# Score ring cut from five to four buffers, and a start-up block of fp16 merge-network instructions on the vector engine

A Trainium2 kernel in raw Bass, reviewed for correctness before it was run.

## The reference

~~~python
import numpy as np
import jax
import jax.numpy as jnp
def _softmax(x, axis=-1):
    return jax.nn.softmax(x, axis=axis)
def _gelu(x):
    return jax.nn.gelu(x, approximate=True)
def _silu(x):
    return jax.nn.silu(x)
def _sigmoid(x):
    return jax.nn.sigmoid(x)
def _layernorm(x, axis=-1, eps=1e-05):
    m = jnp.mean(x, axis=axis, keepdims=True)
    v = jnp.var(x, axis=axis, keepdims=True)
    return (x - m) / jnp.sqrt(v + eps)
def _scatter_add(tgt, idx, src, axis=0):
    return tgt.at[idx].add(src)
def _segment_sum(src, seg, n):
    return jax.ops.segment_sum(src, seg, n)
kernel_name = 'mk_sandwich_d2_jaxref_r8_ad9cd8'
def setup_inputs(seed: int=0):
    np.random.seed(seed)
    _w = jnp.asarray
    def _L0_attn_setup():
        import jax, jax.numpy as jnp
        import numpy as np
        B, S, E, H = (4, 512, 128, 16)
        D = E // H
        def _phi(x):
            return jax.nn.elu(x) + 1.0
        key = jax.random.key(seed)
        k1, k2, k3 = jax.random.split(key, 3)
        x = jax.random.normal(k1, (B, S, E), dtype=jnp.float32)
        W_qkv = jax.random.normal(k2, (E, 3 * E), dtype=jnp.float32) * E ** (-0.5)
        b_qkv = jnp.zeros((3 * E,), dtype=jnp.float32)
        W_proj = jax.random.normal(k3, (E, E), dtype=jnp.float32) * E ** (-0.5)
        b_proj = jnp.zeros((E,), dtype=jnp.float32)
        return {'x': x, 'W_qkv': W_qkv, 'b_qkv': b_qkv, 'W_proj': W_proj, 'b_proj': b_proj}
    _L0_attn_in = _L0_attn_setup()
    def _L0_ffn_setup():
        import jax, jax.numpy as jnp
        import numpy as np
        B, S, D_MODEL, D_FF, E, R, TOP_K = (4, 256, 128, 512, 8, 16, 2)
        key = jax.random.key(seed)
        ks = jax.random.split(key, 9)
        sd = 1.0 / np.sqrt(D_MODEL)
        return {'hidden_states': jax.random.normal(ks[0], (B, S, D_MODEL), jnp.float32), 'wi': jax.random.normal(ks[1], (D_FF, D_MODEL), jnp.float32) * sd, 'bi': jax.random.normal(ks[2], (D_FF,), jnp.float32) * 0.01, 'wo': jax.random.normal(ks[3], (D_MODEL, D_FF), jnp.float32) * (1.0 / np.sqrt(D_FF)), 'bo': jax.random.normal(ks[4], (D_MODEL,), jnp.float32) * 0.01, 'lora_A': jax.random.normal(ks[5], (E, R, D_MODEL), jnp.float32) * sd, 'lora_B': jax.random.normal(ks[6], (E, D_FF, R), jnp.float32) * 0.02, 'gate_w': jax.random.normal(ks[7], (E, D_MODEL), jnp.float32) * sd, 'gate_b': jax.random.normal(ks[8], (E,), jnp.float32) * 0.01}
    _L0_ffn_in = _L0_ffn_setup()
    def _L1_attn_setup():
        import jax, jax.numpy as jnp
        import numpy as np
        B, N, DIM = (2, 256, 128)
        H, DH = (16, 64)
        M = 16
        K = 64
        SCALE = DH ** (-0.5)
        NEG_INF = -jnp.inf
        key = jax.random.key(seed)
        ks = jax.random.split(key, 9)
        s = 0.02
        return {'x': jax.random.normal(ks[0], (B, N, DIM), jnp.float32), 'Wq': jax.random.normal(ks[1], (DIM, H * DH), jnp.float32) * s, 'Wkv': jax.random.normal(ks[2], (DIM, 2 * H * DH), jnp.float32) * s, 'Wo': jax.random.normal(ks[3], (H * DH, DIM), jnp.float32) * s, 'bo': jnp.zeros((DIM,), jnp.float32), 'pre_proj': jax.random.normal(ks[4], (H, H), jnp.float32), 'post_proj': jax.random.normal(ks[5], (H, H), jnp.float32), 'mem_k': jax.random.normal(ks[6], (H, M, DH), jnp.float32), 'mem_v': jax.random.normal(ks[7], (H, M, DH), jnp.float32)}
    _L1_attn_in = _L1_attn_setup()
    def _L1_ffn_setup():
        import jax, jax.numpy as jnp
        import numpy as np
        H = 128
        I = 256
        E = 8
        B, S = (2, 512)
        EPS = 1e-05
        INIT = 0.02
        def _layernorm(x, w, b):
            mu = jnp.mean(x, axis=-1, keepdims=True)
            var = jnp.mean(jnp.square(x - mu), axis=-1, keepdims=True)
            return (x - mu) * jax.lax.rsqrt(var + EPS) * w + b
        key = jax.random.key(seed)
        ks = jax.random.split(key, 9)
        return {'hidden_states': jax.random.normal(ks[0], (B, S, H), jnp.float32), 'ln_w': jnp.ones((H,), jnp.float32), 'ln_b': jnp.zeros((H,), jnp.float32), 'router_w': jax.random.normal(ks[1], (H, E), jnp.float32) * INIT, 'gate_w': jax.random.normal(ks[2], (E, H, I), jnp.float32) * INIT, 'up_w': jax.random.normal(ks[3], (E, H, I), jnp.float32) * INIT, 'down_w': jax.random.normal(ks[4], (E, I, H), jnp.float32) * INIT, 'sh_gate': jax.random.normal(ks[5], (H, I), jnp.float32) * INIT, 'sh_up': jax.random.normal(ks[6], (H, I), jnp.float32) * INIT, 'sh_down': jax.random.normal(ks[7], (I, H), jnp.float32) * INIT}
    _L1_ffn_in = _L1_ffn_setup()
    _d = {'L0_attn_x': _L0_attn_in['x'], 'L0_attn_W_qkv': _L0_attn_in['W_qkv'], 'L0_attn_b_qkv': _L0_attn_in['b_qkv'], 'L0_attn_W_proj': _L0_attn_in['W_proj'], 'L0_attn_b_proj': _L0_attn_in['b_proj'], 'L0_ffn_wi': _L0_ffn_in['wi'], 'L0_ffn_bi': _L0_ffn_in['bi'], 'L0_ffn_wo': _L0_ffn_in['wo'], 'L0_ffn_bo': _L0_ffn_in['bo'], 'L0_ffn_lora_A': _L0_ffn_in['lora_A'], 'L0_ffn_lora_B': _L0_ffn_in['lora_B'], 'L0_ffn_gate_w': _L0_ffn_in['gate_w'], 'L0_ffn_gate_b': _L0_ffn_in['gate_b'], 'L1_attn_Wq': _L1_attn_in['Wq'], 'L1_attn_Wkv': _L1_attn_in['Wkv'], 'L1_attn_Wo': _L1_attn_in['Wo'], 'L1_attn_bo': _L1_attn_in['bo'], 'L1_attn_pre_proj': _L1_attn_in['pre_proj'], 'L1_attn_post_proj': _L1_attn_in['post_proj'], 'L1_attn_mem_k': _L1_attn_in['mem_k'], 'L1_attn_mem_v': _L1_attn_in['mem_v'], 'L1_ffn_ln_w': _L1_ffn_in['ln_w'], 'L1_ffn_ln_b': _L1_ffn_in['ln_b'], 'L1_ffn_router_w': _L1_ffn_in['router_w'], 'L1_ffn_gate_w': _L1_ffn_in['gate_w'], 'L1_ffn_up_w': _L1_ffn_in['up_w'], 'L1_ffn_down_w': _L1_ffn_in['down_w'], 'L1_ffn_sh_gate': _L1_ffn_in['sh_gate'], 'L1_ffn_sh_up': _L1_ffn_in['sh_up'], 'L1_ffn_sh_down': _L1_ffn_in['sh_down']}
    _x0 = _d['L0_attn_x']
    _d['L0_attn_x'] = jax.random.normal(jax.random.fold_in(jax.random.key(seed), 1), (1, 2048, 128), dtype=_x0.dtype)
    del _x0
    return _d
def reference(L0_attn_x, L0_attn_W_qkv, L0_attn_b_qkv, L0_attn_W_proj, L0_attn_b_proj, L0_ffn_wi, L0_ffn_bi, L0_ffn_wo, L0_ffn_bo, L0_ffn_lora_A, L0_ffn_lora_B, L0_ffn_gate_w, L0_ffn_gate_b, L1_attn_Wq, L1_attn_Wkv, L1_attn_Wo, L1_attn_bo, L1_attn_pre_proj, L1_attn_post_proj, L1_attn_mem_k, L1_attn_mem_v, L1_ffn_ln_w, L1_ffn_ln_b, L1_ffn_router_w, L1_ffn_gate_w, L1_ffn_up_w, L1_ffn_down_w, L1_ffn_sh_gate, L1_ffn_sh_up, L1_ffn_sh_down):
    def _L0_attn_ref(x, W_qkv, b_qkv, W_proj, b_proj):
        import jax, jax.numpy as jnp
        import numpy as np
        B, S, E, H = (4, 512, 128, 16)
        D = E // H
        def _phi(x):
            return jax.nn.elu(x) + 1.0
        b, s, _ = x.shape
        qkv = (x @ W_qkv + b_qkv).reshape(b, s, 3, H, D)
        q, k, v = (qkv[:, :, 0], qkv[:, :, 1], qkv[:, :, 2])
        pq, pk = (_phi(q), _phi(k))
        kv = jnp.einsum('bshd,bshm->bhmd', pk, v)
        z = 1.0 / (jnp.einsum('bshd,bhd->bsh', pq, pk.sum(axis=1)) + 1e-06)
        attn = jnp.einsum('bshd,bhmd,bsh->bshm', pq, kv, z)
        attn = attn.reshape(b, s, H * D)
        _proj = attn @ W_proj + b_proj
        return attn
    def _L0_ffn_ref(hidden_states, wi, bi, wo, bo, lora_A, lora_B, gate_w, gate_b):
        import jax, jax.numpy as jnp
        import numpy as np
        B, S, D_MODEL, D_FF, E, R, TOP_K = (4, 256, 128, 512, 8, 16, 2)
        logits = jnp.einsum('bsd,ed->bse', hidden_states, gate_w) + gate_b
        scores = jax.nn.softmax(logits, axis=-1)
        top_v, top_i = jax.lax.top_k(scores, TOP_K)
        val_sum = top_v.sum(axis=-1)
        out = jnp.zeros_like(hidden_states)
        for e in range(E):
            count = (top_i == e).sum(axis=-1).astype(hidden_states.dtype)
            gate = count * val_sum
            inter = jnp.einsum('bsd,fd->bsf', hidden_states, wi) + bi + jnp.einsum('bsr,fr->bsf', jnp.einsum('bsd,rd->bsr', hidden_states, lora_A[e]), lora_B[e])
            h = jax.nn.relu(inter)
            expert_out = jnp.einsum('bsf,df->bsd', h, wo) + bo
            out = out + gate[..., None] * expert_out
        return out
    def _L1_attn_ref(x, Wq, Wkv, Wo, bo, pre_proj, post_proj, mem_k, mem_v):
        import jax, jax.numpy as jnp
        import numpy as np
        B, N, DIM = (2, 256, 128)
        H, DH = (16, 64)
        M = 16
        K = 64
        SCALE = DH ** (-0.5)
        NEG_INF = -jnp.inf
        b, n, _ = x.shape
        q = (x @ Wq).reshape(b, n, H, DH).transpose(0, 2, 1, 3)
        kv = x @ Wkv
        k, v = jnp.split(kv, 2, axis=-1)
        k = k.reshape(b, n, H, DH).transpose(0, 2, 1, 3)
        v = v.reshape(b, n, H, DH).transpose(0, 2, 1, 3)
        k = jnp.concatenate([jnp.broadcast_to(mem_k, (b, H, M, DH)), k], axis=2)
        v = jnp.concatenate([jnp.broadcast_to(mem_v, (b, H, M, DH)), v], axis=2)
        j = n + M
        dots = jnp.einsum('bhid,bhjd->bhij', q, k) * SCALE
        dots = jnp.einsum('bhij,hk->bkij', dots, pre_proj)
        causal = jnp.triu(jnp.ones((n, j), bool), j - n + 1)
        dots = jnp.where(causal, NEG_INF, dots)
        topk_vals = jax.lax.top_k(dots, K)[0]
        thresh = topk_vals[..., -1:]
        dots = jnp.where(dots < thresh, NEG_INF, dots)
        attn = jax.nn.softmax(dots, axis=-1)
        out = jnp.einsum('bhij,bhjd->bhid', attn, v)
        out = out.transpose(0, 2, 1, 3).reshape(b, n, H * DH)
        return out @ Wo + bo
    def _L1_ffn_ref(hidden_states, ln_w, ln_b, router_w, gate_w, up_w, down_w, sh_gate, sh_up, sh_down):
        import jax, jax.numpy as jnp
        import numpy as np
        H = 128
        I = 256
        E = 8
        B, S = (2, 512)
        EPS = 1e-05
        INIT = 0.02
        def _layernorm(x, w, b):
            mu = jnp.mean(x, axis=-1, keepdims=True)
            var = jnp.mean(jnp.square(x - mu), axis=-1, keepdims=True)
            return (x - mu) * jax.lax.rsqrt(var + EPS) * w + b
        b, s, h = hidden_states.shape
        normed = _layernorm(hidden_states, ln_w, ln_b)
        xf = normed.reshape(-1, h)
        logits = xf @ router_w
        top_idx = jnp.argmax(logits, axis=-1)
        top_score = jax.nn.sigmoid(jnp.max(logits, axis=-1))
        def body(acc, ew):
            g, u, d, e = ew
            w = jnp.where(top_idx == e, top_score, 0.0)[:, None]
            xe = xf * w
            hmid = jax.nn.silu(xe @ g) * (xe @ u)
            return (acc + hmid @ d, None)
        routed, _ = jax.lax.scan(body, jnp.zeros_like(xf), (gate_w, up_w, down_w, jnp.arange(E)))
        shared = jax.nn.silu(xf @ sh_gate) * (xf @ sh_up) @ sh_down
        moe_out = (routed + shared).reshape(b, s, h)
        return hidden_states + moe_out
    x = L0_attn_x
    x = x + _layernorm(_L0_attn_ref(_layernorm(x, axis=-1), L0_attn_W_qkv, L0_attn_b_qkv, L0_attn_W_proj, L0_attn_b_proj), axis=-1)
    x = x + _layernorm(_L0_ffn_ref(_layernorm(x, axis=-1), L0_ffn_wi, L0_ffn_bi, L0_ffn_wo, L0_ffn_bo, L0_ffn_lora_A, L0_ffn_lora_B, L0_ffn_gate_w, L0_ffn_gate_b), axis=-1)
    x = x + _layernorm(_L1_attn_ref(_layernorm(x, axis=-1), L1_attn_Wq, L1_attn_Wkv, L1_attn_Wo, L1_attn_bo, L1_attn_pre_proj, L1_attn_post_proj, L1_attn_mem_k, L1_attn_mem_v), axis=-1)
    x = x + _layernorm(_L1_ffn_ref(_layernorm(x, axis=-1), L1_ffn_ln_w, L1_ffn_ln_b, L1_ffn_router_w, L1_ffn_gate_w, L1_ffn_up_w, L1_ffn_down_w, L1_ffn_sh_gate, L1_ffn_sh_up, L1_ffn_sh_down), axis=-1)
    return x
_drawn_inputs = setup_inputs
def setup_inputs(seed=0):
    import zlib
    import numpy as np
    out = dict(_drawn_inputs(seed))
    spreads = {'L0_attn_b_qkv': (0.0, 0.1),
     'L0_attn_b_proj': (0.0, 0.1),
     'L1_attn_bo': (0.0, 0.1),
     'L1_ffn_ln_w': (1.0, 0.6),
     'L1_ffn_ln_b': (0.0, 0.8)}
    factors = {'L0_ffn_bi': 7.699,
     'L0_ffn_bo': 5.639,
     'L0_ffn_gate_b': 26.596,
     'L1_ffn_router_w': 8.0,
     'L1_ffn_gate_w': 8.0,
     'L1_ffn_up_w': 8.0,
     'L1_ffn_down_w': 8.0,
     'L1_ffn_sh_gate': 8.0,
     'L1_ffn_sh_up': 8.0,
     'L1_ffn_sh_down': 8.0}
    for name, (base, spread) in spreads.items():
        noise = np.random.default_rng([zlib.crc32(name.encode()), seed]).standard_normal(out[name].shape)
        drawn = base * np.exp(spread * noise) if base else spread * noise
        out[name] = jnp.asarray(drawn.astype(out[name].dtype))
    for name, factor in factors.items():
        out[name] = (out[name] * factor).astype(out[name].dtype)
    return out
~~~

## The kernel before

This version passed the check below.

Parts that the change does not touch are left out, as marked.

~~~python
from contextlib import ExitStack
import concourse.bass as bass
from concourse import mybir
ALU = mybir.AluOpType
ACT = mybir.ActivationFunctionType
AX = mybir.AxisListType
F32 = mybir.dt.float32
P = 128
TOK = 2048
NT = TOK // P
E0 = 8
FF = 512
H1, DH, MEM, TOPK = 16, 64, 16, 64
INNER = H1 * DH
UNITS = NT * H1
WIDE = MEM + TOK
FI = 256
EPS = 1e-5
LOW = 2.0 ** -30
NS, NA = 5, 4
SC = 1024
BIG_ = 2.0 ** 90
NEAR = 2.0 ** -22
FIRST_FAST = H1
CH = 16
HALF = 2.0 ** 23
CUT = 56
_INS = ['L0_attn_x', 'L0_attn_W_qkv', 'L0_attn_b_qkv', 'L0_ffn_wi', 'L0_ffn_bi', 'L0_ffn_wo', 'L0_ffn_bo',
        'L0_ffn_lora_A', 'L0_ffn_lora_B', 'L0_ffn_gate_w', 'L0_ffn_gate_b', 'L1_attn_Wq', 'L1_attn_Wkv', 'L1_attn_Wo',
        'L1_attn_bo', 'L1_attn_pre_proj', 'L1_attn_mem_k', 'L1_attn_mem_v', 'L1_ffn_ln_w', 'L1_ffn_ln_b',
        'L1_ffn_router_w', 'L1_ffn_gate_w', 'L1_ffn_up_w', 'L1_ffn_down_w', 'L1_ffn_sh_gate', 'L1_ffn_sh_up',
        'L1_ffn_sh_down']
def wide(t):
    return MEM + P * (t + 1)
def slots(t):
    return -(-wide(t) // SC)
class Fills:
    def __init__(self):
        self.names, self.engine = [], []
    def add(self, name, engine):
        self.names.append(name)
        self.engine.append(engine)
    def index(self, name):
        return self.names.index(name)
    def drained(self, n):
        return self.engine[:n + 1].count(self.engine[n])
def plan_fills():
    f = Fills()
    for b in range(4):
        f.add(("h", 0, b), "act")
    for b in range(8):
        f.add(("kv", b), "act")
    for b in range(4):
        f.add(("q", b), "dve")
    f.add("kvsum", "dve")
    for b in range(8):
        f.add(("att", b), "dve")
    for n in ("wi", "wo", "loraB", "loraA_gate"):
        f.add(n, "act")
    for b in range(4):
        f.add(("h", 1, b), "act")
    f.add("logit0", "dve")
    for b in range(4):
        f.add(("lowrank", b), "dve")
    for k in range(2):
        for b in range(4):
            f.add(("pick", k, b), "act")
    for b in range(4):
        for n in range(8):
            f.add(("mid", b, n), "act")
        f.add(("ffn0", b), "dve")
    for b in range(4):
        f.add(("wqk", b), "act")
    f.add("memk", "act")
    f.add("memscore", "act")
    for g in range(4):
        f.add(("G", g), "act")
    for b in range(4):
        f.add(("h", 2, b), "act")
    for t in range(NT):
        for b in range(2):
            f.add(("v", t, b), "act")
    return f
def plan_ffn1():
    f = Fills()
    for b in range(4):
        f.add(("xf", b), "act")
    f.add("logit1", "dve")
    for b in range(4):
        f.add(("xs", b), "act")
    def up(n):
        for i in range(2):
            f.add(("g", *divmod(n, 4), i), "act")
            f.add(("u", *divmod(n, 4), i), "dve")
    up(0)
    for n in range(4 * (E0 + 1)):
        if n + 1 < 4 * (E0 + 1):
            up(n + 1)
        f.add(("d", *divmod(n, 4)), "dve")
    return f
def build(nc, out, x, Wqkv, bqkv, wi, bi, wo, bo0, loraA, loraB, gate_w, gate_b, Wq, Wkv, Wo, bo1, pre, mem_k, mem_v,
          ln_w, ln_b, router_w, gw1, uw1, dw1, shg, shu, shd):
    fills, ffills = plan_fills(), plan_ffn1()
    with ExitStack() as ctx:
        def sb(name, shape, dt=F32):
            return ctx.enter_context(nc.sbuf_tensor(name, shape, dt))
        def sem(name):
            return ctx.enter_context(nc.semaphore(name))
        Xw = sb("Xw", [P, WIDE])
        X = Xw[:, 0:TOK].rearrange("p (t c) -> p t c", t=NT)
        Y = sb("Y", [P, NT, P])
        hT = sb("hT", [P, TOK])
        BIG = sb("BIG", [P, NT * INNER])
        SA = sb("SA", [P, (NS + NA - 1) * WIDE])
        G = sb("G", [P, H1, P])
        Mk = sb("Mk", [P, H1 * MEM])
        qT = sb("qT", [P, H1, P])
        PT = sb("PT", [P, 4, 512])
        Wo_sb = sb("Wo_sb", [P, 8, P])
        mvd = sb("mvd", [P, 2, 512])
        Pm = sb("Pm", [P, H1, MEM])
        PmT = sb("PmT", [P, 2, P])
        O = sb("O", [P, INNER])
        OT = sb("OT", [P, 8, P])
        m8 = sb("m8", [P, 2, 8, 8])
        cand = sb("cand", [P, 2, CH, 8])
        r8 = sb("r8", [P, 2, H1, 8])
        one8 = sb("one8", [P, 8])
        place = sb("place", [P, 8])
        cutb = sb("cutb", [P, 2, H1])
        cutt = sb("cutt", [P, 2])
        cnt = sb("cnt", [P, 2, H1])
        idx = sb("idx", [P, 2, H1])
        thr = sb("thr", [P, 2])
        thrb = sb("thrb", [P, 4])
        tie = sb("tie", [P, 1])
        doubt = sb("doubt", [32, 4])
        doubts = sb("doubts", [32, 2, 32])
        flag = sb("flag", [1, 1], mybir.dt.int32)
        negm = sb("negm", [P, 4])
        den = sb("den", [P, 2, H1])
        rden = sb("rden", [P, 2, H1])
        tz = SA[:, 12000:12512]
        tb = sb("tb", [P, 16], mybir.dt.bfloat16)
        s_tz = ctx.enter_context(nc.semaphore("s_tz"))
        ident = sb("ident", [P, P])
        cmask = sb("cmask", [P, P])
        onerow = sb("onerow", [1, P])
        tworow = sb("tworow", [1, P])
        rank8 = sb("rank8", [P, NT, E0])
        rows = sb("rows", [1, 256 + E0 + P + P])
        bcol = sb("bcol", [P, 1 + 4])
        st6 = sb("st6", [P, NT, 6])
        mv = sb("mv", [P, NT, 2])
        std = sb("std", [P, NT])
        rstd = sb("rstd", [P, NT])
        sm = sb("sm", [P, 8, NT])
        rt = sb("rt", [P, 4, NT, E0])
        rw_sb = sb("rw_sb", [P, E0])
        gwT = sb("gwT", [P, E0])
        w0 = BIG[:, 12288:16384]
        Wqkv_sb = w0[:, 0:384]
        wiT = w0[:, 384:896]
        woT = w0[:, 896:1408].rearrange("p (f d) -> p f d", f=4)
        lAT = w0[:, 1408:1536]
        lBT = w0[:, 1536:2048]
        kvm = w0[:, 2048:2192]
        ksum = w0[:, 2192:2193]
        bdm = w0[:, 2304:2304 + P]
        kvr = BIG[:, 0:NT * 257].rearrange("p (t c) -> p t c", t=NT)
        pqT = BIG[:, 4112:4112 + TOK]
        pickT = BIG[:, 0:2 * TOK].rearrange("p (k c) -> p k c", k=2)
        mid = BIG[:, 4096:4096 + 8192].rearrange("p (r n c) -> p r n c", r=2, n=8)
        V = BIG[:, :].rearrange("p (t c) -> p t c", t=NT)
        T1 = SA[:, 0:2048]
        T2 = SA[:, 2048:4096]
        pick = SA[:, 0:4096].rearrange("p (k t c) -> p k t c", k=2, t=NT)
        wstage = SA[:, 4096:4096 + 1792]
        wi_r = wstage[:, 0:512].rearrange("p (f c) -> p f c", f=4)
        wo_r = wstage[:, 512:1024]
        lB_r = wstage[:, 1024:1536].rearrange("p (f e r) -> p f e r", f=4, e=E0)
        lA_r = wstage[:, 1536:1664]
        gw_r = wstage[0:E0, 1664:1792]
        Wq_r = SA[:, 6144:7168]
        Wk_r = SA[:, 7168:8192]
        mk_r = SA[0:MEM, 8192:9216]
        Wv_sb = SA[:, 9216:10240]
        pre_b = SA[:, 10240:10368].rearrange("p (c k) -> p c k", c=8)
        WqT = SA[:, 4096:5120].rearrange("p (c n) -> p c n", c=8)
        WkT = SA[:, 5120:6144].rearrange("p (c n) -> p c n", c=8)
        mkT = SA[:, 10368:10496].rearrange("p (c m) -> p c m", c=8)
        mkS = SA[:, 2048:4096].rearrange("p (c k m) -> p c k m", c=8, k=H1)
        S = [SA[:, n * WIDE:(n + 1) * WIDE] for n in range(NS)]
        A = [SA[:, (NS + n) * WIDE:(NS + n + 1) * WIDE] for n in range(NA - 1)] + [Xw[:, :]]
        gw_sb = SA[:, 0:2304].rearrange("p (e i) -> p e i", e=E0 + 1)
        uw_sb = SA[:, 2304:4608].rearrange("p (e i) -> p e i", e=E0 + 1)
        dw_sb = SA[:, 4608:6912].rearrange("p (e i d) -> p e i d", e=E0 + 1, i=2)
        N1 = SA[:, 6912:8960].rearrange("p (t c) -> p t c", t=NT)
        acc = SA[:, 8960:11008].rearrange("p (t c) -> p t c", t=NT)
        xsT = SA[:, 11008:13056]
        lnw = SA[:, 13056:13312].rearrange("p (a c) -> p a c", a=2)
        sg = BIG[:, 0:2048].rearrange("p (r c) -> p r c", r=4)
        hm = BIG[:, 2048:6144].rearrange("p (r i c) -> p r i c", r=4, i=2)
        XS = BIG[:, 6144:8192].rearrange("p (t c) -> p t c", t=NT)
        WkS = BIG[:, 4096:4096 + 8192].rearrange("p (r c k n) -> p r c k n", r=2, c=8, k=4)
        banks = [ctx.enter_context(nc.psum_tensor(f"bank{n}", [P, 2, 512] if n < 4 and n % 2 == 0 else [P, 512], F32))
                 for n in (0, 2, 4, 5, 6, 7)]
        bank = [banks[0][:, 0, :], banks[0][:, 1, :], banks[1][:, 0, :], banks[1][:, 1, :],
                banks[2][:, :], banks[3][:, :], banks[4][:, :], banks[5][:, :]]
        score = [banks[0][:, :, :].rearrange("p a b -> p (a b)"), banks[1][:, :, :].rearrange("p a b -> p (a b)")]
        s_x, s_w0, s_stage, s_wa, s_mv, s_wf, s_ln = (sem(n) for n in
                                                      ("s_x", "s_w0", "s_stage", "s_wa", "s_mv", "s_wf", "s_ln"))
        s_const = sem("s_const")
        s_put, s_got = sem("s_put"), sem("s_got")
# ... lines 215 to 297 left out
        def _(pool):
# ... lines 299 to 322 left out
            for s in range(UNITS + 4):
                if FIRST_FAST <= s - 1 < UNITS:
                    u = s - 1
                    n = wide(u // H1)
                    pool.wait_ge(s_over, u - FIRST_FAST + 1)
                    pool.tensor_tensor(A[u % NA][:, 0:n], S[u % NS][:, 0:n], A[u % NA][:, 0:n], ALU.subtract)\
                        .then_inc(s_below, 1)
                if 2 <= s < UNITS + 2:
# ... lines 331 to 334 left out
                    else:
                        pool.wait_ge(s_lose, u - FIRST_FAST + 1)
                    pool.tensor_tensor(A[u % NA][:, 0:n], S[u % NS][:, 0:n], A[u % NA][:, 0:n], ALU.subtract)\
                        .then_inc(s_min, 1)
                if 3 <= s < UNITS + 3:
                    u = s - 3
                    pool.wait_ge(s_prob, u + 1)
                    if u % 8 == 0 and u >= 16:
                        pool.wait_ge(s_tfill, tbase["m", u // 8 - 2] + 1)
                    pool.tensor_copy(Pm[:, u % H1, :], A[u % NA][:, 0:MEM]).then_inc(s_pm, 1)
        @block.scalar
        def _(act):
            acts = [0]
            def link(ins):
                acts[0] += 1
                ins.then_inc(s_act, 1)
# ... lines 351 to 416 left out
            def scores(u):
                t = u // H1
                if u % H1 == 0:
                    for h in range(2):
                        act.wait_ge(s_qfill, 2 * t + h + 1)
                        act.activation(qT[:, 8 * h:8 * h + 8, :].rearrange("p k n -> p (k n)"), score[h], ACT.Copy)\
                            .then_inc(s_qT, 1)
                if u >= NS:
                    act.wait_ge(s_min, u - NS + 1)
                for c in range(slots(t)):
                    w = min(SC, wide(t) - SC * c)
                    act.wait_ge(s_sfill, sbase[u] + c + 1)
                    act.activation(S[u % NS][:, SC * c:SC * c + w], score[(sbase[u] + c) % 2][:, 0:w], ACT.Copy)\
                        .then_inc(s_sdrain, 1)
            def turned(first, count):
                for n in range(first, first + count):
# ... lines 433 to 435 left out
                    if kind == "p":
                        w = min(512, P * (v // H1 + 1) - 512 * c)
                        k = pcount[n]
                        if k >= 4:
# ... lines 440 to 448 left out
            for s in range(-2, UNITS + 3):
                u = s - 1
                if FIRST_FAST <= u < UNITS:
                    t, h = divmod(u, H1)
                    n = wide(t)
                    act.wait_ge(s_tfill, tbase[u - NA] + -(-((u - NA) // H1 + 1) // 4))
                    act.wait_ge(s_pm, u - NA + 1)
                    act.wait_ge(s_cut, u - FIRST_FAST + 1)
                    act.activation(A[u % NA][:, 0:n], S[u % NS][:, 0:n], ACT.Sign, bias=cutb[:, t % 2, h:h + 1], scale=BIG_,
                                   accum_out=cnt[:, t % 2, h:h + 1]).then_inc(s_cnt, 1)
                    act.wait_ge(s_cnt, u - FIRST_FAST + 1)
                    act.activation(A[u % NA][:, 0:n], S[u % NS][:, 0:n], ACT.Relu, bias=cutb[:, t % 2, h:h + 1], scale=BIG_)\
                        .then_inc(s_over, 1)
                u = s - 2
                if FIRST_FAST <= u < UNITS:
                    n = wide(u // H1)
                    act.wait_ge(s_keep, u + 1)
                    act.activation(A[u % NA][:, 0:n], S[u % NS][:, 0:n], ACT.Relu, bias=thrb[:, u % 4:u % 4 + 1], scale=-BIG_)\
                        .then_inc(s_lose, 1)
                if s + 2 < UNITS:
                    scores(s + 2)
                u = s - 3
                if 0 <= u < UNITS:
                    n = wide(u // H1)
                    act.wait_ge(s_min, u + 1)
                    act.activation(A[u % NA][:, 0:n], A[u % NA][:, 0:n], ACT.Exp, bias=negm[:, u % 4:u % 4 + 1],
                                   scale=1.0 / LOW, accum_out=den[:, u // H1 % 2, u % H1:u % H1 + 1]).then_inc(s_prob, 1)
                    end = tbase[u + 1] if u + 1 < UNITS else len(pieces)
# ... lines 477 to 500 left out
        def _(pe):
# ... lines 502 to 629 left out
            def scores(u):
# ... lines 631 to 641 left out
                for c in range(-(-n // 512)):
                    slot = sbase[u] + c // 2
                    if c % 2 == 0 and slot - 2 >= sbase[u - h]:
                        pe.wait_ge(s_sdrain, slot - 1)
                    a, b = 512 * c, min(512 * c + 512, n)
                    to = score[slot % 2][:, a - SC * (c // 2):b - SC * (c // 2)]
                    d0 = max(a, n - P)
                    masked = d0 < b
                    if c == 0:
# ... lines 651 to 662 left out
            def values(u):
# ... lines 664 to 670 left out
                def turn(c):
                    n = n0 + c
                    if n >= 2:
                        pe.wait_ge(s_tdrain, n - 1)
                    blocks = min(4, t + 1 - 4 * c)
                    for i in range(blocks):
                        j = 4 * c + i
                        last = pe.transpose(bank[4 + n % 2][:, P * i:P * i + P],
                                            A[u % NA][:, MEM + P * j:MEM + P * j + P], ident[:, :])
                    last.then_inc(s_tfill, 1)
                def product(c):
                    n = n0 + c
                    pe.wait_ge(s_tdrain, n + 1)
                    blocks = min(4, t + 1 - 4 * c)
                    for i in range(blocks):
                        j = 4 * c + i
# ... lines 687 to 736 left out
                last.then_inc(s_ffill, 1)
            pe.wait_ge(s_fdrain_a, 4)
            pe.wait_ge(s_ln, 48)
            k = open_ffill("logit1")
            for t in range(NT):
                last = pe.matmul(k[:, E0 * t:E0 * t + E0], hT[:, P * t:P * t + P], rw_sb[:, :], start=True, stop=True)
            last.then_inc(s_ffill, 1)
            pe.wait_ge(s_rows, 5)
            for b in range(4):
                k = open_ffill(("xs", b))
                for i in range(4):
                    last = pe.transpose(k[:, P * i:P * i + P], XS[:, 4 * b + i, :], ident[:, :])
                last.then_inc(s_ffill, 1)
            pe.wait_ge(s_fdrain_a, 8)
            pe.wait_ge(s_wf, 16 * 6)
            def up(n):
                e, b = divmod(n, 4)
                src = (xsT if e < E0 else hT[:, :])[:, 512 * b:512 * b + 512]
                for i in range(2):
                    for kind, w in (("g", gw_sb), ("u", uw_sb)):
                        k = open_ffill((kind, e, b, i))
                        pe.matmul(k, w[:, e, P * i:P * i + P], src, start=True, stop=True).then_inc(s_ffill, 1)
            def down(n):
                e, b = divmod(n, 4)
                pe.wait_ge(s_fdrain_v, ffills.drained(ffills.index(("u", e, b, 1))))
                k = open_ffill(("d", e, b))
                for i in range(4):
                    for c in range(2):
                        last = pe.matmul(k[:, P * i:P * i + P], hm[:, n % 4, c, P * i:P * i + P], dw_sb[:, e, c, :],
                                         start=(c == 0), stop=(c == 1))
                last.then_inc(s_ffill, 1)
            up(0)
            for n in range(4 * (E0 + 1)):
                if n + 1 < 4 * (E0 + 1):
                    up(n + 1)
                down(n)
        @block.vector
        def _(dve):
            done = [0]
            def mark(ins):
                done[0] += 1
                ins.then_inc(s_dve, 1)
            def link(ins):
                mark(ins)
                dve.wait_ge(s_dve, done[0])
            norms = [0]
            def normalize(src, dst):
                norms[0] += 1
                for t in range(NT):
                    mark(dve.bn_stats(st6[:, t, :], src[:, t, :]))
                dve.wait_ge(s_dve, done[0])
                for t in range(NT):
                    mark(dve.bn_aggr(mv[:, t, :], st6[:, t, :]))
                dve.wait_ge(s_dve, done[0])
                dve.tensor_scalar(mv[:, :, 1], mv[:, :, 1], EPS, None, ALU.add).then_inc(s_var, 1)
                dve.wait_ge(s_std, norms[0])
                link(dve.reciprocal(rstd[:, :], std[:, :]))
                for t in range(NT):
                    mark(dve.tensor_scalar(dst[:, t, :], src[:, t, :], mv[:, t, 0:1], rstd[:, t:t + 1],
                                           ALU.subtract, ALU.mult))
                dve.wait_ge(s_dve, done[0])
            def drained(name):
                n = fills.index(name)
                dve.wait_ge(s_fill, n + 1)
                return bank[n % 8]
            def bc(ap, n):
                return ap.unsqueeze(len(ap.shape)).to_broadcast(list(ap.shape) + [n])
            T1r = T1.rearrange("p (t c) -> p t c", t=NT)
            dve.memset(tz[:, :], 0.25).then_inc(s_tz, 1)
            dve.wait_ge(s_tz, 1)
            link(dve.max(tb[:, 0:8], tz[:, 0:128]))
            dve.wait_ge(s_x, 16)
            normalize(X, Y)
            dve.sem_inc(s_rows, 1)
            for b in range(4):
                k = drained(("q", b))
                dve.tensor_scalar(pqT[:, 512 * b:512 * b + 512], k, bcol[:, 0:1], None, ALU.add).then_inc(s_drain_v, 1)
            keys = kvr[:, :, 0:P]
            dve.wait_ge(s_drain_a, fills.drained(fills.index(("kv", 7))))
            dve.tensor_scalar(T1r, keys, 0.0, None, ALU.min).then_inc(s_phi_in, 1)
            dve.wait_ge(s_drain_v, 4)
            dve.tensor_scalar(T2, pqT, 0.0, None, ALU.min).then_inc(s_phi_in, 1)
            dve.wait_ge(s_phi, 1)
            dve.scalar_tensor_tensor(out=keys, in0=keys, scalar=0.0, in1=T1r, op0=ALU.max, op1=ALU.add).then_inc(s_pk, 1)
            dve.wait_ge(s_phi, 2)
            dve.scalar_tensor_tensor(out=pqT, in0=pqT, scalar=0.0, in1=T2, op0=ALU.max, op1=ALU.add).then_inc(s_pq, 1)
            k = drained("kvsum")
            dve.wait_ge(s_const, 3 + 2 * E0 + 3)
            mark(dve.tensor_tensor(kvm[:, 0:P], k[:, 0:P], bdm[:, :], ALU.mult))
            dve.tensor_copy(ksum, k[:, P:P + 1]).then_inc(s_drain_v, 1)
            dve.wait_ge(s_drain_v, 5)
            dve.wait_ge(s_dve, done[0])
            dve.tensor_scalar(kvm[:, P:P + 16], bdm[:, :].rearrange("p (b m) -> p b m", b=16)[:, :, 0], ksum, None,
                              ALU.mult).then_inc(s_kvm, 1)
            for b in range(8):
                k = drained(("att", b)).rearrange("p (t c) -> p t c", t=2)
                d = sm[:, 0:4, :].rearrange("p a t -> p (a t)")[:, 0:32].rearrange("p (t h) -> p t h", t=2)
                link(dve.tensor_scalar(d, k[:, :, P:P + 16], 1e-6, None, ALU.add))
                link(dve.reciprocal(d, d))
                dve.tensor_tensor(Y[:, 2 * b:2 * b + 2, :].rearrange("p t (h m) -> p t h m", h=16),
                                  k[:, :, 0:P].rearrange("p t (h m) -> p t h m", h=16), bc(d, 8), ALU.mult)\
                    .then_inc(s_drain_v, 1)
                dve.wait_ge(s_drain_v, 6 + b)
            normalize(Y, T1r)
            link(dve.tensor_tensor(X[:, :, :], X[:, :, :], T1r, ALU.add))
            normalize(X, Y)
            dve.sem_inc(s_rows, 1)
            k = drained("logit0")
            L, oh1, oh2, tmp = rt[:, 0], rt[:, 1], rt[:, 2], rt[:, 3]
            dve.tensor_copy(L.rearrange("p t e -> p (t e)"), k[:, 0:NT * E0]).then_inc(s_drain_v, 1)
            dve.wait_ge(s_drain_v, fills.drained(fills.index("logit0")))
            link(dve.tensor_reduce(sm[:, 0, :], L, AX.X, ALU.max))
            dve.tensor_tensor(L, L, bc(sm[:, 0, :], E0), ALU.subtract).then_inc(s_logit, 1)
            dve.wait_ge(s_exp, 1)
            link(dve.tensor_reduce(sm[:, 1, :], L, AX.X, ALU.add))
            dve.wait_ge(s_const, 3 + 2 * E0 + 3)
            def first_max(values, best, onehot):
                link(dve.tensor_reduce(best, values, AX.X, ALU.max))
                link(dve.tensor_tensor(tmp, values, bc(best, E0), ALU.is_equal))
                link(dve.tensor_tensor(tmp, tmp, rank8[:, :, :], ALU.mult))
                link(dve.tensor_reduce(sm[:, 7, :], tmp, AX.X, ALU.max))
                link(dve.tensor_tensor(onehot, tmp, bc(sm[:, 7, :], E0), ALU.is_equal))
            first_max(L, sm[:, 2, :], oh1)
            link(dve.scalar_tensor_tensor(out=L, in0=oh1, scalar=-2.0, in1=L, op0=ALU.mult, op1=ALU.add))
            first_max(L, sm[:, 3, :], oh2)
            link(dve.tensor_tensor(sm[:, 2, :], sm[:, 2, :], sm[:, 3, :], ALU.add))
            link(dve.reciprocal(sm[:, 1, :], sm[:, 1, :]))
            link(dve.tensor_tensor(sm[:, 2, :], sm[:, 2, :], sm[:, 1, :], ALU.mult))
            for n in range(2):
                for b in range(4):
                    k = drained(("lowrank", b)).rearrange("p (t e r) -> p t e r", t=4, e=E0)
                    ins = dve.tensor_tensor(pick[:, n, 4 * b:4 * b + 4, :].rearrange("p t (e r) -> p t e r", e=E0), k,
                                            bc((oh1, oh2)[n][:, 4 * b:4 * b + 4, :], MEM), ALU.mult)
                    if n == 1:
                        ins.then_inc(s_drain_v, 1)
                    else:
                        mark(ins)
                dve.wait_ge(s_dve, done[0])
                if n:
                    dve.wait_ge(s_drain_v, fills.drained(fills.index(("lowrank", 3))))
                dve.sem_inc(s_pick, 1)
            for b in range(4):
                k = drained(("ffn0", b))
                for i in range(4):
                    t = 4 * b + i
                    ins = dve.tensor_scalar(Y[:, t, :], k[:, P * i:P * i + P], sm[:, 2, t:t + 1], None, ALU.mult)
                    if i < 3:
                        mark(ins)
                ins.then_inc(s_drain_v, 1)
                if b == 1:
                    dve.wait_ge(s_wa, 16 * 7)
                    link(dve.tensor_scalar(pre_b, pre_b, DH ** -0.5 * LOW, None, ALU.mult))
            dve.wait_ge(s_dve, done[0])
            dve.wait_ge(s_drain_v, fills.drained(fills.index(("ffn0", 3))))
            dve.wait_ge(s_drain_a, fills.drained(fills.index("memk")))
            dve.tensor_tensor(mkS, mkT.unsqueeze(2).to_broadcast([P, 8, H1, MEM]), bc(pre_b, MEM), ALU.mult)\
                .then_inc(s_mkS, 1)
            for g in range(4):
                if g >= 2:
                    dve.wait_ge(s_fill, fills.index(("G", g - 2)) + 1)
                for c in range(8):
                    ins = dve.tensor_tensor(WkS[:, g % 2, c], WkT[:, c, :].unsqueeze(1).to_broadcast([P, 4, P]),
                                            bc(pre_b[:, c, 4 * g:4 * g + 4], P), ALU.mult)
                    if c < 7:
                        mark(ins)
# ... lines 902 to 904 left out
            normalize(Y, T1r)
            link(dve.tensor_tensor(X[:, :, :], X[:, :, :], T1r, ALU.add))
            normalize(X, Y)
            dve.sem_inc(s_rows, 1)
            def direct(u):
                t = u // H1
                n = wide(t)
                s_, a_, m_ = S[u % NS][:, 0:n], A[u % NA][:, 0:n], m8[:, u % 2]
                dve.wait_ge(s_sdrain, sbase[u + 1])
                link(dve.max(m_[:, 0, :], s_))
                if u == NA - 1:
                    dve.wait_ge(s_put, 16)
                if u >= NA:
                    dve.wait_ge(s_tfill, tbase[u - NA] + -(-((u - NA) // H1 + 1) // 4))
                    dve.wait_ge(s_pm, u - NA + 1)
                if u >= 4:
                    dve.wait_ge(s_prob, u - 3)
                mark(dve.tensor_scalar(negm[:, u % 4:u % 4 + 1], m_[:, 0, 0:1], -1.0 / LOW, None, ALU.mult))
                link(dve.match_replace(a_, m_[:, 0, :], s_, -2.0))
                for r in range(1, 8):
                    link(dve.max(m_[:, r, :], a_))
                    if r < 7:
                        link(dve.match_replace(a_, m_[:, r, :], a_, -2.0))
                dve.tensor_scalar(a_, s_, m_[:, 7, 7:8], 2.0, ALU.is_lt, ALU.mult).then_inc(s_keep, 1)
            def normalized(half):
                t, g = divmod(half, 2)
                dve.wait_ge(s_half, half + 1)
                if g == 0 and t:
                    dve.wait_ge(s_tfill, tbase["o", t - 1] + 2)
                link(dve.reciprocal(rden[:, t % 2, 8 * g:8 * g + 8], den[:, t % 2, 8 * g:8 * g + 8]))
                dve.tensor_tensor(O[:, 512 * g:512 * g + 512].rearrange("p (h d) -> p h d", h=8),
                                  bank[6 + g].rearrange("p (h d) -> p h d", h=8),
                                  bc(rden[:, t % 2, 8 * g:8 * g + 8], DH), ALU.mult).then_inc(s_O, 1)
            def chunk(u, c):
                t = u // H1
                if c == 0:
                    dve.wait_ge(s_sdrain, sbase[u + 1])
                ins = dve.max(cand[:, u % 2, c, :], S[u % NS][:, c:wide(t):CH])
                if c == CH - 1:
                    mark(ins)
                    chunks_done[u] = done[0]
            def below(u):
# ... lines 947 to 949 left out
                mark(dve.tensor_scalar(cutt[:, u % 2:u % 2 + 1], cnt[:, t % 2, h:h + 1], -0.5, TOPK - n / 2 + 0.25,
                                       ALU.mult, ALU.add))
                at = done[0]
                dve.wait_ge(s_below, u - FIRST_FAST + 1)
                mark(dve.max(r8[:, t % 2, h, :], A[u % NA][:, 0:n]))
                dve.wait_ge(s_dve, at)
                mark(dve.tensor_scalar(idx[:, t % 2, h:h + 1], cutt[:, u % 2:u % 2 + 1], HALF, -HALF, ALU.add, ALU.add))
                below_done[u] = done[0]
            def pick_threshold(u):
                t, h = divmod(u, H1)
                dve.wait_ge(s_dve, below_done[u])
                mark(dve.scalar_tensor_tensor(out=one8[:, :], in0=place[:, :], scalar=idx[:, t % 2, h:h + 1],
                                              in1=r8[:, t % 2, h, :], op0=ALU.is_equal, op1=ALU.mult,
                                              accum_out=thr[:, u % 2:u % 2 + 1]))
                mark(dve.scalar_tensor_tensor(out=tie[:, :], in0=r8[:, t % 2, h, 1:2], scalar=-BIG_,
                                              in1=cutb[:, t % 2, h:h + 1], op0=ALU.mult, op1=ALU.is_le))
                thr_done[u] = done[0]
            def scale_threshold(u):
                dve.wait_ge(s_dve, thr_done[u])
                if u >= FIRST_FAST + 4:
                    dve.wait_ge(s_lose, u - FIRST_FAST - 3)
                dve.tensor_scalar(thrb[:, u % 4:u % 4 + 1], thr[:, u % 2:u % 2 + 1], BIG_, None, ALU.mult)\
                    .then_inc(s_keep, 1)
            def doubt_rows(u):
                dve.wait_ge(s_dve, thr_done[u])
                for g in range(4):
                    rows_g = slice(32 * g, 32 * g + 32)
                    mark(dve.scalar_tensor_tensor(out=doubt[:, g:g + 1], in0=thr[rows_g, u % 2:u % 2 + 1], scalar=0.0,
                                                  in1=tie[rows_g, :], op0=ALU.is_equal, op1=ALU.max))
                thr_done[u] = done[0]
            def doubt_max(u):
                dve.wait_ge(s_dve, thr_done[u])
                mark(dve.tensor_reduce(doubts[:, 0, 0:1], doubt[:, :], AX.X, ALU.max))
                thr_done[u] = done[0]
            def doubt_turn(u):
# ... lines 985 to 987 left out
            def doubt_any(u):
                dve.wait_ge(s_dve, thr_done[u])
                mark(dve.tensor_reduce(flag[:, :], doubts[0:1, 1, :], AX.X, ALU.max))
                thr_done[u] = done[0]
            def settle(u):
                t, h = divmod(u, H1)
                n = wide(t)
                s_, a_, m_ = S[u % NS][:, 0:n], A[u % NA][:, 0:n], r8[:, t % 2, h, :]
                dve.wait_ge(s_dve, thr_done[u])
                doubtful = dve.value_load(flag[0:1, 0:1], min_val=0, max_val=1)
                with dve.If(doubtful != 0):
                    for r in range(8):
                        dve.max(m_, a_ if r else s_)
                        dve.drain()
                        if r < 7:
# ... lines 1003 to 1007 left out
            def fast(u):
# ... lines 1009 to 1012 left out
                for r in range(CUT // 8):
                    mark(dve.max(m_[:, r, :], c_))
                    at = done[0]
                    if more:
                        chunk(u + 1, 2 * r)
                    if r == 0:
                        dve.wait_ge(s_dve, at)
                        if u >= 4:
                            dve.wait_ge(s_prob, u - 3)
                        mark(dve.tensor_scalar(negm[:, u % 4:u % 4 + 1], m_[:, 0, 0:1], -1.0 / LOW, None, ALU.mult))
                        if u - 2 >= FIRST_FAST:
                            pick_threshold(u - 2)
# ... lines 1025 to 1038 left out
                v = m_[:, CUT // 8 - 1, 7:8]
                mark(dve.tensor_scalar(cutt[:, u % 2:u % 2 + 1], v, -BIG_ * (1 - NEAR), None, ALU.mult))
                at = done[0]
                if more:
                    chunk(u + 1, 13)
                dve.wait_ge(s_dve, at)
                dve.scalar_tensor_tensor(out=cutb[:, t % 2, h:h + 1], in0=v, scalar=-BIG_ * (1 + NEAR),
                                         in1=cutt[:, u % 2:u % 2 + 1], op0=ALU.mult, op1=ALU.max).then_inc(s_cut, 1)
                if more:
                    chunk(u + 1, 14)
                    chunk(u + 1, 15)
            chunks_done, below_done, thr_done = {}, {}, {}
            link(dve.memset(doubts[:, :, :], 0.0))
            for s in range(UNITS + 5):
                if s < FIRST_FAST:
# ... lines 1054 to 1071 left out
            dve.wait_ge(s_got, 16)
            link(dve.tensor_tensor(X[:, :, :], X[:, :, :], N1, ALU.add))
            normalize(X, Y)
            normalize(Y, N1)
            dve.wait_ge(s_ln, 48)
            link(dve.tensor_tensor(N1, N1, lnw[:, 0, :].unsqueeze(1).to_broadcast([P, NT, P]), ALU.mult))
            dve.tensor_tensor(N1, N1, lnw[:, 1, :].unsqueeze(1).to_broadcast([P, NT, P]), ALU.add).then_inc(s_rows, 1)
            n = ffills.index("logit1")
# ... lines 1080 to 1084 left out
            dve.wait_ge(s_sig, 1)
            dve.tensor_tensor(XS, N1, bc(sm[:, 5, :], P), ALU.mult).then_inc(s_rows, 1)
            def ff(name):
                n = ffills.index(name)
                dve.wait_ge(s_ffill, n + 1)
                return bank[n % 8]
            def hidden(n):
# ... lines 1092 to 1094 left out
                for i in range(2):
                    dve.wait_ge(s_fdrain_a, ffills.drained(ffills.index(("g", e, b, i))))
                    dve.tensor_tensor(hm[:, n % 4, i, :], sg[:, (2 * n + i) % 4, :], ff(("u", e, b, i)), ALU.mult)\
                        .then_inc(s_fdrain_v, 1)
            def gather(n):
# ... lines 1100 to 1107 left out
                for i in range(4):
                    t = 4 * b + i
                    ins = dve.scalar_tensor_tensor(out=Y[:, t, :], in0=k[:, P * i:P * i + P], scalar=oh1[:, t, e:e + 1],
                                                   in1=Y[:, t, :], op0=ALU.mult, op1=ALU.add)
                    if i < 3:
                        mark(ins)
# ... lines 1114 to 1123 left out
def kernel(**inputs):
# ... lines 1125 to 1129 left out
    for name in _INS:
        a = np.ascontiguousarray(inputs[name])
        arrays[f"in_{name}"] = a
        args.append(nc.dram_tensor(f"in_{name}", a.shape, mybir.dt.from_np(a.dtype), kind="ExternalInput").ap())
    out = nc.dram_tensor("out", (1, TOK, P), F32, kind="ExternalOutput").ap()
# ... lines 1135 to 1137 left out
~~~

## The change

The attention phase keeps one fewer score row buffer in `SA`, which frees about 8 KiB per partition for later fp16 work. All ring addresses and the reuse wait derive from `NS`, so the pipeline keeps its shape with less slack. At start-up, before `x` is waited for, the vector engine runs the instruction forms a sorted-merge top-k would need: a strided `max`, fp32-to-fp16 max/min against a reversed operand, a strided min-reduce and a mixed-dtype compare-multiply. They work on scratch data that nothing else reads.

~~~diff
--- before.py
+++ after.py
@@ -16,9 +16,9 @@
 WIDE = MEM + TOK
 FI = 256
 EPS = 1e-5
 LOW = 2.0 ** -30
-NS, NA = 5, 4
+NS, NA = 4, 4
 SC = 1024
 BIG_ = 2.0 ** 90
 NEAR = 2.0 ** -22
 FIRST_FAST = H1
@@ -139,10 +139,11 @@
         flag = sb("flag", [1, 1], mybir.dt.int32)
         negm = sb("negm", [P, 4])
         den = sb("den", [P, 2, H1])
         rden = sb("rden", [P, 2, H1])
-        tz = SA[:, 12000:12512]
-        tb = sb("tb", [P, 16], mybir.dt.bfloat16)
+        tz = SA[:, 12000:14048]
+        th = sb("th", [P, 2, 512], mybir.dt.float16)
+        tb = sb("tb", [P, 256], mybir.dt.bfloat16)
         s_tz = ctx.enter_context(nc.semaphore("s_tz"))
         ident = sb("ident", [P, P])
         cmask = sb("cmask", [P, P])
         onerow = sb("onerow", [1, P])
@@ -803,9 +804,18 @@
                 return ap.unsqueeze(len(ap.shape)).to_broadcast(list(ap.shape) + [n])
             T1r = T1.rearrange("p (t c) -> p t c", t=NT)
             dve.memset(tz[:, :], 0.25).then_inc(s_tz, 1)
             dve.wait_ge(s_tz, 1)
-            link(dve.max(tb[:, 0:8], tz[:, 0:128]))
+            cd = tz[:, 0:512].rearrange("p (i l u) -> p i l u", i=8, l=16)
+            link(dve.max(cd[:, :, 3, 1], tz[:, 512:640].rearrange("p (a b) -> p a b", b=8)[:, :, 0:4]))
+            w0 = th[:, 0].rearrange("p (i l u) -> p i l u", i=16, l=8)
+            w1 = th[:, 1].rearrange("p (i l u) -> p i l u", i=32, l=4)
+            link(dve.tensor_tensor(w0[:, 0:8], cd[:, :, 0:8, :], cd[:, ::-1, 8:16, :], ALU.max))
+            link(dve.tensor_tensor(w0[:, 8:16], cd[:, :, 0:8, :], cd[:, ::-1, 8:16, :], ALU.min))
+            link(dve.tensor_tensor(w1[:, 0:16], w0[:, :, 0:4, :], w0[:, ::-1, 4:8, :], ALU.max))
+            link(dve.tensor_tensor(w1[:, 16:32], w0[:, :, 0:4, :], w0[:, ::-1, 4:8, :], ALU.min))
+            link(dve.tensor_reduce(tz[:, 700:704], th[:, 0, 0:224].rearrange("p (i u) -> p u i", u=4), AX.X, ALU.min))
+            link(dve.scalar_tensor_tensor(out=tz[:, 800:864].rearrange("p (a b) -> p a b", a=4), in0=th[:, 1, 0:64].rearrange("p (a b) -> p a b", a=4), scalar=0.5, in1=tz[:, 0:64].rearrange("p (a b) -> p a b", a=4), op0=ALU.is_lt, op1=ALU.mult))
             dve.wait_ge(s_x, 16)
             normalize(X, Y)
             dve.sem_inc(s_rows, 1)
             for b in range(4):
~~~

## The check

The check is the build for the chip, then a run in the instruction-level simulator with its race detector on. The run must end, and the outputs must be finite and agree with the reference within bounds. The ways it can end:

A. it passes
B. a data race: two accesses to the same memory (SBUF, PSUM or DRAM) that nothing orders, a PSUM bank conflict among them
C. a semaphore race: a wait that different increments can meet, or an increment or clear that is not ordered with a wait and can change what the wait sees
D. deadlock or hang: instructions wait on each other for ever, whether the build finds the cycle, the simulator stops, or the run times out
E. NaN or inf turns up in an output or on the way
F. wrong values: finite, but they differ from the reference by more than the check allows
G. a read of memory that was never written or still holds another tile's data, or an access out of bounds
H. the build refuses the kernel: no space, an operand or instruction that the hardware rules do not allow, or a check of the builder such as low-precision accumulation
I. the chip stops the program with an error

## The review, before the run

**Space and bounds.** `SA` becomes 7 × 2064 = 14448 columns. `tz` ends at 14048, `lnw` at 13312 and `xsT` at 13056, so all fit. The ring gives up 8256 bytes; `th` takes 2048 and `tb` grows by 480.

**Score ring reuse.** `act.wait_ge(s_min, u - NS + 1)` now waits for the Pool subtraction of unit u-4. That is the last read of `S[u % NS]`. For the fast units, the Vector reads (chunks, settle) come before `s_keep`, the ScalarE reads before `s_lose`, and the subtraction waits on `s_lose`.

**Deadlock, fast units.**
- At ScalarE step s, `scores(s + 2)` needs Pool's `s_min` for unit s-2.
- That needs `s_lose` for s-2, issued earlier in the same ScalarE step, and Pool's preceding "below" of s-1, whose `s_over` is also earlier in that step.
- Pool's older `Pm` copy, unit s-4, needs `s_prob` from ScalarE step s-1.
- The old order already put the `s_keep` wait for s-2 ahead of `scores(s + 2)`, so only Pool latency is added.

**Deadlock, direct units.**
- `scores(v + 4)` needs direct(v). That needs `scores(v)`, `s_prob` of v-4 (ScalarE step v-1), `Pm` of v-4 and the transposes of v-4.
- The fast path already requires the transposes of u-4 before `scores(u + 3)`, a tighter demand on PE.
- The Vector loop runs to `UNITS + 5`, which suggests normalization of a half about five steps after its last unit. The `s_keep` values needed by then are already out.

**Moved regions.**
- S[0..3] keep columns 0:8256. A[0], A[1] and A[2] move to 8256, 10320 and 12384.
- `Wv_sb` and most of `mk_r` now lie under A[0] instead of S[4]. A[0] is first written by direct(0) after `dve.wait_ge(s_sdrain, sbase[u + 1])`, which follows ScalarE, `s_sfill` and PE, hence the last V matmul.
- `pre_b` and `mkT` are last read by the Vector engine itself.
- `N1` (6912:8960) now overlaps A[0], but it is written after the last output projection, which needs every transpose and `Pm` copy.
- `lnw` lies in today's A[2], which occupies the range A[1] had. Its load wait is not shown; it must already cover all attention readers unless fitted to one ring slot.

**Start-up block: ordering and initialization.**
- The memset covers all 2048 columns and `s_tz` is awaited. Every later instruction uses `link`, so each waits for the previous one.
- `th[:, 0]` gets 256 + 256 elements and `th[:, 1]` the same, each before it is read.
- Known early `SA` users end at 10496, so 12000:14048 is private until direct(2), on the same engine.
- The local `w0` shadows the outer name only inside the vector function; `kvm`, `ksum` and `bdm` are already bound.
- The eight links replace one; visible waits on `s_dve` use `done[0]`.

**Start-up block: shapes.**
- `max`: output [P,8] with step 64, input [P,16,4], 64 values.
- First pair: [P,8,8,4] on all three operands. Second pair: [P,16,4,4]. Three free dims are already used by the attention scaling and `mkS`.
- Reduce: [P,4,56] to [P,4], a min into fp32, so no low-precision accumulation.
- Compare-multiply: [P,4,16] throughout, fp16 with fp32 inputs. The Vector engine computes in fp32 internally.
- All inputs start in partition 0, so there is no cross-quadrant pair. No PSUM is touched.

**Least trusted place.** `cd[:, ::-1, 8:16, :]` and `w0[:, ::-1, 4:8, :]`. No earlier visible line uses a negative slice step. The Trainium skill's SBUF page reports backward steps measured on VectorE reads, so the hardware and back end accept the pattern. The slice starts at 7·64+32 = 480 and steps -64 down to 32, within bounds. What remains is whether the slicing layer accepts it. The three-dimensional `max` input is a smaller doubt of the same kind.

**Numerics.** No result of the block reaches the output, and 0.25 is exact in fp16. The ring depth changes no arithmetic.

Chances: A 68%, B 4%, C 1%, D 4%, E 1%, F 2%, G 2%, H 17%, I 1%.

Forecast: A.

## The result

The version passed the check.

## An earlier try

An earlier version of this change was refused by the build:

~~~text
AssertionError: ran out of SBUF while allocating tensor rt (dt.float32[128, 4, 16, 8]); need 2048B, have 448B (base=228896, top=229344)
  line 1145, in kernel: build(nc, out, *args)
  line 159, in build: rt = sb("rt", [P, 4, NT, E0])
  line 106, in sb: return ctx.enter_context(nc.sbuf_tensor(name, shape, dt))
~~~

From that version to this one:

~~~diff
--- before.py
+++ after.py
@@ -11,19 +11,19 @@
 E0 = 8
 FF = 512
 H1, DH, MEM, TOPK = 16, 64, 16, 64
 INNER = H1 * DH
 UNITS = NT * H1
 WIDE = MEM + TOK
 FI = 256
 EPS = 1e-5
 LOW = 2.0 ** -30
-NS, NA = 5, 4
+NS, NA = 4, 4
 SC = 1024
 BIG_ = 2.0 ** 90
 NEAR = 2.0 ** -22
 FIRST_FAST = H1
 CH = 16
 HALF = 2.0 ** 23
 CUT = 56
 _INS = ['L0_attn_x', 'L0_attn_W_qkv', 'L0_attn_b_qkv', 'L0_ffn_wi', 'L0_ffn_bi', 'L0_ffn_wo', 'L0_ffn_bo',
         'L0_ffn_lora_A', 'L0_ffn_lora_B', 'L0_ffn_gate_w', 'L0_ffn_gate_b', 'L1_attn_Wq', 'L1_attn_Wkv', 'L1_attn_Wo',
~~~

## Which parts matter

Each of these was run through the same check:

- the change without its part at lines 20 to 20 (from `NS, NA = 5, 4`) of the kernel before: was refused by the build ("AssertionError: ran out of SBUF while allocating tensor rt (dt.float32[128, 4, 16, 8]); need 2048B, have 448B (base=228896, top=229344) /   line 1145, in kernel: build(nc, out, *args) /   line 159, in build: rt = sb("rt", [P, 4, NT, E0])")
- the change without its part at lines 807 to 807 (from `link(dve.max(tb[:, 0:8], tz[:, 0:128]))`) of the kernel before: passed the check

## Why

**Space decided it, and two runs show that.** The earlier try had the enlarged scratch with `NS, NA = 5, 4`, and the build refused it at `rt`: it needed 2048 B and had 448 B. Changing only that line to `NS, NA = 4, 4` gave the version that passed. Leaving that line out of the change gave the same refusal again.

The printed sizes agree. `th` is 2 × 512 × 2 = 2048 bytes per partition. `tb` grows from 32 to 512 bytes, so the new scratch costs 2528. `rt`, `rw_sb` and `gwT` want 2112 bytes where 448 were left, a shortage of 1664 as far as the printed allocations go. `SA` falls from 8 × 2064 to 7 × 2064 columns, which returns 8256 bytes.

**`tz` still fits.** It costs no allocation because it is a view of `SA`. `SA[:, 12000:14048]` ends below 14448, and `lnw` ends at 13312.

**Four score buffers are enough, and the wait follows `NS`.** The reuse wait is `act.wait_ge(s_min, u - NS + 1)`, and `S`, `A` and every `u % NS` derive from the same name. A wait left at a literal 5 would have let ScalarE overwrite a row that Pool was still reading (not run).

In ScalarE's step s the code order is: the Sign and Relu of unit s-1, the Relu that raises `s_lose` for unit s-2, `scores(s + 2)`, then the Exp of unit s-3. With `NS` at 4, `scores(s + 2)` waits for `s_min` ≥ s-1, so the last unit needed is s-2.

Pool raises that after the `s_over` of unit s-1 and the `s_lose` of unit s-2. ScalarE issues both earlier in the same step. At s = 20, `scores(22)` waits for 19 counts. Unit 18's subtraction needs the third `s_lose`, and Pool's preceding subtraction for unit 19 needs the fourth `s_over`. Both precede `scores(22)`.

**There is no step left below four.** With `NS` at 3, `scores(s + 2)` would need unit s-1's subtraction. Its `s_lose` comes in ScalarE's step s+1, after the waiting instruction in the same stream, so ScalarE would wait for itself. `SA` would also have 12384 columns, fewer than `tz` and `lnw` use. Neither was run.

**Moved buffers.** A[0] now occupies exactly the columns S[4] had, 8256 to 10320, over `Wv_sb`. Its first writer is `direct`, behind `dve.wait_ge(s_sdrain, sbase[u + 1])`. A[2] has the range A[1] had, which contains `lnw`.

**The start-up block.** `dve.memset(tz[:, :], 0.25)` fills all of `tz`, and `s_tz` is awaited. Each of the seven instructions sits in `link`, which waits for it. Both halves of `th` get 512 values before they are read; omitting one of a max/min pair would leave half of a row unwritten (not run).

The build accepted the reversed operands. The change without the part at line 807, which brings in these seven instructions, also passed. So the ring change stands without the block, and no checked output needs it.

**Not settled.** Nothing checks the numbers the block computes, because no output uses them. The waits behind the reloads of `gw_sb` and `lnw` are in lines left out. For those, the clean run is the evidence.

## On a chip

The block's reversed operands and its mixed-dtype instructions have no chip measurement of this form behind them here. The Trainium skill's page on SBUF measured backward reads on VectorE only for uint16 with a step of one row, so fp32 and fp16 `tensor_tensor` operands of this shape rest on the build and the simulator. For the shorter ring on a chip, nothing beyond the semaphore order in the code is shown.

## The review in hindsight

The forecast was right. The deciding steps were the space line, "The ring gives up 8256 bytes; `th` takes 2048 and `tb` grows by 480", and the trace of `scores(s + 2)` against `s_lose` and `s_over` in the same ScalarE step. The first is what separates this version from the refused one. The second shows that depth four closes no cycle between ScalarE and Pool in the fast steps.

There are two real flaws and one omission, none of which changed the letter. "The eight links replace one" is a miscount: the block has seven linked instructions, and `link` counts for itself. The claim that measured backward steps mean "the hardware and back end accept the pattern" reaches beyond the page, which measured uint16 reads with a step of one row. The review also stopped at "only Pool latency is added" and did not note that four is the smallest depth this order allows, which the same trace shows with `NS` at 3.

## What to carry to other kernels

When a change adds scratch, add up the bytes per partition it takes and returns; here one ring buffer decided between a refusal and a build. When a ring is made shorter, find the last unit the reuse wait needs and check that every instruction of the waiting engine itself that leads to its release comes earlier in that engine's stream, and follow the other engines' waits the same way. Recompute every fixed-column view of the shrunken tensor against its new width. A block whose results nothing reads shows by passing that its forms build and run in the simulator, not that its numbers are right.
